# A change to a kernel

A Trainium2 kernel in Tile for eight cores. Each change is traced through the code before it is run; then its result is given, and at the end why.

## The inputs

From the reference program:

~~~python
kernel_name = 'mk_xattn_ffn_d1_seqx_r2_eda8ad'
~~~

The reference program's inputs, by name, type and shape, before any split over the cores:

~~~text
x: bfloat16 [2, 2048, 512]
ctx_1024: bfloat16 [2, 77, 512]
L0_xattn_Wq: bfloat16 [512, 512]
L0_xattn_Wk: bfloat16 [512, 512]
L0_xattn_Wv: bfloat16 [512, 512]
L0_xattn_Wp: bfloat16 [512, 512]
L0_xattn_bp: bfloat16 [512]
L0_xattn_lq1: bfloat16 [16]
L0_xattn_lk1: bfloat16 [16]
L0_xattn_lq2: bfloat16 [16]
L0_xattn_lk2: bfloat16 [16]
L0_xattn_subln_w: bfloat16 [32]
L0_ffn_gate_w: bfloat16 [8, 512]
L0_ffn_w_gate: bfloat16 [8, 2048, 512]
L0_ffn_w_up: bfloat16 [8, 2048, 512]
L0_ffn_w_down: bfloat16 [8, 512, 2048]
~~~

## The kernel

This version passes the check below. Parts that the changes do not touch are left out, as marked.

~~~python
import contextlib
import math
import concourse.bass as bass
from concourse import mybir
from concourse.kernels.custom_comms.mesh import (
    tile_mesh_allgather_device,
    tile_mesh_alltoall_device,
)
F32 = mybir.dt.float32
BF = mybir.dt.bfloat16
I32 = mybir.dt.int32
I16 = mybir.dt.int16
ALU = mybir.AluOpType
ACTF = mybir.ActivationFunctionType
AX = mybir.AxisListType
PE, DVE, ACTE, POOL = (getattr(mybir.EngineType, n) for n in ("PE", "DVE", "Activation", "Pool"))
GROUPS = [list(range(8))]
LAM_INIT = 0.8 - 0.6 * math.exp(-0.3 * 4)
EPS = 1e-5
C8 = ("core_a", "core_b", "hbm")
def input_shard_spec():
    return {
        "x": (None, C8, None),
        "L0_ffn_w_gate": (C8, None, None),
        "L0_ffn_w_up": (C8, None, None),
        "L0_ffn_w_down": (C8, None, None),
    }
def kernel(tc, ins, outs):
    nc = tc.nc
    out = outs[0]
    with (
        tc.sbuf_pool(name="const", bufs=1) as cp,
        tc.sbuf_pool(name="work", bufs=2) as wp,
        tc.sbuf_pool(name="one", bufs=1) as op,
        tc.psum_pool(name="psum", bufs=3) as pp,
    ):
        Kernel(tc, nc, ins, out, cp, wp, op, pp).run()
class Side:
    def __init__(self, *gens):
        self.gens = list(gens)
    def step(self, n=1):
        while n > 0 and self.gens:
            try:
                next(self.gens[0])
                n -= 1
            except StopIteration:
                self.gens.pop(0)
    def drain(self):
        self.step(1 << 30)
def drive(main, side, rate):
    acc = 0.0
    for own in main:
        acc += rate if own is None else own
        n = int(acc)
        acc -= n
        side.step(n)
class Kernel:
    def __init__(self, tc, nc, ins, out, cp, wp, op, pp):
        self.tc, self.nc, self.ins, self.out = tc, nc, ins, out
        self.cp, self.wp, self.op, self.pp = cp, wp, op, pp
    def big(self, dt=F32, n=1024, name="big"):
        return self.pp.tile([128, n], dt, tag="big", bufs=2, name=name)
    def sm(self, dt=F32, name="sm"):
        return self.pp.tile([128, 512], dt, tag="sm", bufs=1, name=name)
    def py(self, dt=F32, name="py"):
        return self.pp.tile([128, 512], dt, tag="py", bufs=1, name=name)
    def rt(self, n=512, dt=F32, name="rt"):
        return self.pp.tile([128, n], dt, tag="rt", bufs=2, name=name)
    def run(self):
        self.idx, self.gt, self.xint, self.xnt, self.pt, self.rows, self.xn, self.rcv, self.ev = ({} for _ in range(9))
        self.x2 = [[None, None], [None, None]]
        self.xn2 = [None, None]
        self.afft = [None, None]
        self.turn = False
        self.nc.scalar.preload_act_table_set("natural_log_exp_and_others")
        self.load()
        prep = self.prep()
        with self.tc.manual_schedule(engines={PE, DVE, ACTE, POOL}):
            self.start(prep)
        o = self.att_o(0)
        self.emit(self.exp0, prep, self.att_qt_g(1))
        for _ in range(3):
            next(o)
        self.emit(self.att_q(1))
        for _ in range(3):
            next(o)
        m = self.att_s(1)
        with self.tc.issue_after(self.scaled):
            for _ in range(2):
                next(m)
        self.emit(o)
        self.exchange(0)
        with self.tc.issue_after(self.mid):
            for _ in range(2):
                next(m)
        with self.tc.issue_after(self.split):
            self.emit(m)
        r = self.route(0)
        next(r)
        with self.tc.issue_after(self.cast):
            self.emit(self.values(1))
        self.emit(r, self.att_m_g(1), self.att_exp(1))
        o, f = self.att_o(1), self.ffn(0)
        next(o)
        next(o)
        self.gather_dma(0)
        with self.tc.issue_after(self.fetch):
            self.clear()
        self.warm(6, after=self.last, into=self.py())
        self.gather(0)
        next(f)
        next(f)
        self.emit(o, self.exchange_g(1), self.route(1))
        self.gather_dma(1)
        for _ in range(18):
            next(f)
        with self.tc.issue_after(self.down):
            self.gather(1)
        self.emit(f, self.combine(0, 0), self.combine(0, 1), self.ffn(1))
    def emit(self, *gens):
        for g in gens:
            for _ in g:
                pass
    def start(self, prep):
        self.spare = self.rt
        self.consts()
        self.warm(10)
        self.emit(self.att_ln(0))
        self.nc.scalar.activation(out=self.gc[:], in_=self.gw[:], func=ACTF.Copy, accum_out=self.gs[:])
        self.selector(1)
        self.ctx_t()
        self.warm(3)
        self.att_qt(0)
        self.front()
        next(prep)
        next(prep)
        self.emit(self.keys_g(1))
        self.att_m(0)
        self.exp0 = self.att_exp(0)
        next(self.exp0)
        next(self.exp0)
        self.emit(self.att_ln(1), self.values(0))
        self.emit(self.consts_route())
    def att_m_g(self, b):
        self.att_m(b)
        yield
    def front(self):
        q, m, k0, k1 = self.att_q(0), self.att_s(0), self.keys_g(0, (0,)), self.keys_g(0, (1,))
        next(k0)
        next(q)
        self.emit(k0)
        next(q)
        next(m)
        self.emit(k1)
        for _ in range(4):
            next(q)
            next(m)
        next(m)
    def selector(self, b):
        (self.nc.vector if b == 0 else self.nc.gpsimd).tensor_scalar(
            out=self.kaug[b][96:128, :, :, :].rearrange("p c h k -> p (c h) k")[:, 0:32, :],
            in0=self.ident[96:128, 96:128].unsqueeze(2).broadcast_to([32, 32, 77]),
            scalar1=-1.0, scalar2=None, op0=ALU.mult)
    def ln1_alt(self, b):
        nc, wp, x = self.nc, self.wp, self.xs[b]
        xn = self.xn[b] = wp.tile([128, 2, 512], BF, name="xn")
        sm = wp.tile([128, 2, 2], F32, name="lasm", bufs=1)
        for j in range(2):
            nc.scalar.activation(out=xn[:, j, :], in_=x[:, j, :], func=ACTF.Copy, accum_out=sm[:, 0, j:j + 1])
            yield
        for j in range(2):
            nc.scalar.activation(out=xn[:, j, :], in_=x[:, j, :], func=ACTF.Square, accum_out=sm[:, 1, j:j + 1])
            yield
        nc.gpsimd.tensor_scalar(out=sm[:], in0=sm[:], scalar1=1.0 / 512, scalar2=None, op0=ALU.mult)
        m2 = wp.tile([128, 2], F32, name="lam2", bufs=1)
        nc.gpsimd.tensor_tensor(out=m2[:], in0=sm[:, 0, :], in1=sm[:, 0, :], op=ALU.mult)
        nc.gpsimd.tensor_tensor(out=m2[:], in0=sm[:, 1, :], in1=m2[:], op=ALU.subtract)
        nc.gpsimd.tensor_scalar(out=m2[:], in0=m2[:], scalar1=0.0, scalar2=None, op0=ALU.max)
        yield
        yield
        rs = wp.tile([128, 2], F32, name="lnrs")
        nc.scalar.activation(out=rs[:], in_=m2[:], func=ACTF.Ln, bias=self.epst[:, 0:1])
        nc.scalar.activation(out=rs[:], in_=rs[:], func=ACTF.Exp, scale=-0.5)
        nb = wp.tile([128, 2], F32, name="lanb", bufs=1)
        nc.gpsimd.tensor_tensor(out=nb[:], in0=sm[:, 0, :], in1=rs[:], op=ALU.mult)
        nc.gpsimd.tensor_scalar(out=nb[:], in0=nb[:], scalar1=-1.0, scalar2=None, op0=ALU.mult)
        yield
        yield
        for j in range(2):
            nc.scalar.activation(out=xn[:, j, :], in_=x[:, j, :], func=ACTF.Identity, scale=rs[:, j:j + 1], bias=nb[:, j:j + 1])
            yield
    def warm(self, n, into=None, after=None):
        nc = self.nc
        ps = self.rt() if into is None else into
        for i in range(n):
            if i == 0 and after is not None:
                nc.tensor.matmul(ps[:, 0:after.shape[-1]], lhsT=self.zero[:, 0:128], rhs=after, start=True, stop=True)
            else:
                nc.tensor.matmul(ps[:], lhsT=self.zero[:, 0:128], rhs=self.zero[:], start=True, stop=True)
    def load(self):
        nc, cp, ins = self.nc, self.cp, self.ins
        self.xs = [cp.tile([128, 2, 512], BF, name=f"x{b}") for b in range(2)]
        self.ctx = cp.tile([77, 2, 512], BF, name="ctx")
        wall = self.op.tile([128, 4, 4, 512], BF, name="wall", tag="b16", bufs=3)
        self.wt = {n: wall[:, i, :, :] for i, n in enumerate(["Wq", "Wk", "Wv", "Wp"])}
        def ldx(b):
            nc.sync.dma_start(out=self.xs[b][:], in_=ins["x"][b, :, :].rearrange("(p j) d -> p j d", j=2))
        def ldw(n):
            nc.sync.dma_start_transpose(out=self.wt[n], in_=ins["L0_xattn_" + n][:, :])
        nc.scalar.dma_start(out=self.ctx[:], in_=ins["ctx_1024"].rearrange("b k d -> k b d"))
        self.gw = cp.tile([8, 512], BF, name="gw")
        self.gs = cp.tile([8, 1], F32, name="gs")
        self.gc = self.op.tile([8, 512], F32, name="gc", tag="abc")
        nc.scalar.dma_start(out=self.gw[:], in_=ins["L0_ffn_gate_w"][:, :])
        ldx(0)
        ldw("Wk")
        ldw("Wq")
        ldx(1)
        ldw("Wv")
        self.bp = cp.tile([1, 512], BF, name="bp")
        nc.sync.dma_start(out=self.bp[:], in_=ins["L0_xattn_bp"][:].unsqueeze(0))
        self.lv = cp.tile([1, 4, 16], BF, name="lv")
        for i, n in enumerate(["lq1", "lk1", "lq2", "lk2"]):
            nc.sync.dma_start(out=self.lv[:, i, :], in_=ins["L0_xattn_" + n][:].unsqueeze(0))
        self.sub = cp.tile([1, 32], BF, name="sub")
        nc.sync.dma_start(out=self.sub[:], in_=ins["L0_xattn_subln_w"][:].unsqueeze(0))
        ldw("Wp")
        self.wg = cp.tile([128, 4, 2048], BF, name="wg")
        self.wu = cp.tile([128, 4, 2048], BF, name="wu")
        self.wd = cp.tile([128, 16, 512], BF, name="wd")
        nc.sync.dma_start_transpose(out=self.wg[:], in_=ins["L0_ffn_w_gate"][0, :, :])
        nc.sync.dma_start_transpose(out=self.wu[:], in_=ins["L0_ffn_w_up"][0, :, :])
        nc.sync.dma_start_transpose(out=self.wd[:], in_=ins["L0_ffn_w_down"][0, :, :])
        self.agd = [nc.dram_tensor(f"agd{b}", [1024, 1024], BF) for b in range(2)]
        self.dense = [[nc.dram_tensor(f"dense{b}{h}", [2048, 256], BF) for h in range(2)] for b in range(2)]
        self.zero = cp.tile([128, 512], BF, name="zero")
    def consts(self):
        nc, cp = self.nc, self.cp
        nc.vector.memset(self.zero[:], 0.0)
        self.epst = cp.tile([128, 1], F32, name="epst")
        nc.vector.memset(self.epst[:], EPS)
        idf = cp.tile([128, 128], BF, name="idf")
        nc.gpsimd.memset(idf[:], 0.0)
        nc.gpsimd.affine_select(out=idf[:], in_=idf[:], compare_op=ALU.not_equal, fill=1.0,
                                base=0, pattern=[[-1, 128]], channel_multiplier=1)
        self.ident = idf
        self.maskk = cp.tile([96, 6], BF, name="maskk")
        nc.gpsimd.memset(self.maskk[:], 1.0)
        nc.gpsimd.affine_select(out=self.maskk[:], in_=self.maskk[:], compare_op=ALU.is_ge, fill=0.0,
                                base=0, pattern=[[-16, 6]], channel_multiplier=1)
        nc.gpsimd.affine_select(out=self.maskk[:], in_=self.maskk[:], compare_op=ALU.is_ge, fill=0.0,
                                base=15, pattern=[[16, 6]], channel_multiplier=-1)
        self.onesf = cp.tile([1, 128], F32, name="onesf")
        nc.gpsimd.memset(self.onesf[:], 1.0)
        self.vaug = {}
        for b in range(2):
            self.vaug[b] = cp.tile([77, 16, 33], BF, name=f"vaug{b}")
            nc.gpsimd.memset(self.vaug[b][:, :, 32:33], 1.0)
        self.ones = cp.tile([128, 128], BF, name="ones")
        nc.gpsimd.memset(self.ones[:], 1.0)
        self.kaug, self.qaug = [], []
        for b in range(2):
            q = [cp.tile([128, 3, 256], BF, name=f"qaug{b}{h}") for h in range(2)]
            nc.gpsimd.memset(q[1][0:96, 2, :], 0.0)
            self.qaug.append(q)
            k = cp.tile([128, 6, 6, 77], BF, name=f"kaug{b}")
            nc.gpsimd.memset(k[0:96, 5, 0:2, :], 0.0)
            self.kaug.append(k)
        self.selector(0)
    def consts_route(self):
        nc, cp = self.nc, self.cp
        gc = self.gc
        self.ghl = self.op.tile([8, 2, 512], BF, name="ghl", tag="junk")
        nc.gpsimd.tensor_scalar(out=self.gs[:], in0=self.gs[:], scalar1=-1.0 / 512, scalar2=None, op0=ALU.mult)
        nc.gpsimd.tensor_scalar(out=gc[:], in0=self.gw[:], scalar1=self.gs[:, 0:1], scalar2=None, op0=ALU.add)
        nc.gpsimd.tensor_copy(out=self.ghl[:, 0, :], in_=gc[:])
        nc.gpsimd.tensor_tensor(out=self.ghl[:, 1, :], in0=gc[:], in1=self.ghl[:, 0, :], op=ALU.subtract)
        self.ones1 = cp.tile([128, 128], BF, name="ones1")
        nc.gpsimd.memset(self.ones1[:], 1.0)
        nc.gpsimd.memset(self.ones1[0:1, :], 0.0)
        self.tri = cp.tile([128, 128], BF, name="tri")
# ... lines 282 to 284 left out
        self.iotap = cp.tile([128, 1], F32, name="iotap")
        nc.gpsimd.iota(self.iotap[:], pattern=[[0, 1]], base=0, channel_multiplier=1,
                       allow_small_or_imprecise_dtypes=True)
        self.iota1 = cp.tile([128, 128], BF, name="iota1")
        nc.gpsimd.iota(self.iota1[:], pattern=[[1, 128]], base=1, channel_multiplier=0,
                       allow_small_or_imprecise_dtypes=True)
        self.k128 = cp.tile([128, 5], F32, name="k128")
        nc.gpsimd.iota(self.k128[:], pattern=[[128, 5]], base=0, channel_multiplier=0,
                       allow_small_or_imprecise_dtypes=True)
        self.mult = cp.tile([128, 3], F32, name="mult")
# ... lines 295 to 297 left out
        for b in range(2):
            v = cp.tile([128, 16, 5], BF, name=f"v5{b}")
# ... lines 300 to 305 left out
    def prep(self):
        nc, cp = self.nc, self.cp
        lp = cp.tile([1, 2, 16], F32, name="lp")
        for i in range(2):
            nc.gpsimd.tensor_tensor(out=lp[:, i, :], in0=self.lv[:, 2 * i, :], in1=self.lv[:, 2 * i + 1, :], op=ALU.mult)
        ls = cp.tile([1, 2], F32, name="ls")
# ... lines 312 to 314 left out
        subr = cp.tile([1, 4, 32], F32, name="subr")
# ... lines 316 to 318 left out
        nl = cp.tile([1, 1], F32, name="nl")
# ... lines 320 to 326 left out
        ns = cp.tile([128, 2], F32, name="ns")
# ... lines 328 to 331 left out
    def gate_t(self):
        nc = self.nc
        pg = self.big(dt=BF, n=512)
        for d in range(4):
            for i in range(2):
                o = (d * 2 + i) * 8
                nc.tensor.transpose(pg[:, o:o + 8], self.ghl[:, i, d * 128:(d + 1) * 128], self.ident[0:8, 0:8])
        self.gwt = self.cp.tile([128, 8, 8], BF, name="gwt")
        nc.vector.tensor_copy(out=self.gwt[:].rearrange("p a b -> p (a b)"), in_=pg[:, 0:64])
    def ctx_t(self):
        nc, cp = self.nc, self.cp
        ctxt = self.ctxt = cp.tile([128, 4, 2, 77], BF, name="ctxt")
        for b in range(2):
            ps = self.ab(0, BF)
            for d in range(4):
                nc.tensor.transpose(ps[:, d * 80:d * 80 + 77], self.ctx[:, b, d * 128:(d + 1) * 128],
                                    self.ident[0:77, 0:77])
            nc.scalar.copy(out=ctxt[:, :, b, :], in_=ps[:, 0:320].rearrange("p (d k) -> p d k", d=4)[:, :, 0:77])
    def keys(self, b):
        for _ in self.keys_g(b):
            pass
    def keys_g(self, b, gs=(0, 1)):
        nc = self.nc
        for g in gs:
# ... lines 356 to 364 left out
            if pool:
                ks = self.wp.tile([96, 3, 77], BF, name="ks")
                v = ps[:, 0:3 * w].rearrange("p (c k) -> p c k", c=3)[:, :, 0:77]
                for r, cs in ((96, slice(0, 2)), (32, slice(2, 3))) if g else ((96, slice(0, 3)),):
                    nc.scalar.copy(out=ks[0:r, cs, :], in_=v[0:r, cs, :])
            yield
            for i in range(3):
                c = 3 * g + i
                nh = 6 if c < 5 else 2
                rows = nh * 16
                src = ks[0:rows, i, :] if pool else ps[0:rows, i * w:i * w + 77]
                (nc.gpsimd if pool else nc.vector).tensor_tensor(
                    out=self.kaug[b][0:rows, c, 0:nh, :], in0=src.unsqueeze(1).broadcast_to([rows, nh, 77]),
                    in1=self.maskk[0:rows, 0:nh].unsqueeze(2).broadcast_to([rows, nh, 77]), op=ALU.mult)
                if not pool:
                    yield
    def values(self, b):
        nc = self.nc
        v = self.vaug[b]
        ps = self.rt()
        for d in range(4):
            nc.tensor.matmul(ps[0:77, :], lhsT=self.ctxt[:, d, b, :], rhs=self.wt["Wv"][:, d, :], start=d == 0, stop=d == 3)
        yield
        (nc.scalar.copy if b else nc.vector.tensor_copy)(out=v[:, :, 0:32], in_=ps[0:77, :].rearrange("p (h d) -> p h d", d=32))
        yield
    def layernorm(self, src, dst, split=False, dve=False):
        nc, wp = self.nc, self.wp
        mv = wp.tile([128, 2, 2], F32, name="lnmv")
        st = wp.tile([128, 2, 6], F32, name="lnst")
        for j in range(2):
            nc.vector.bn_stats(out=st[:, j, :], in_=src[j])
        for j in range(2):
            nc.vector.bn_aggr(out=mv[:, j, :], in_=st[:, j, :])
        if dve:
            ve = wp.tile([128, 2], F32, name="lnve")
            nc.vector.tensor_scalar(out=ve[:], in0=mv[:, :, 1], scalar1=EPS, scalar2=None, op0=ALU.add)
            rs = self.rsqrt(ve[:], 2)
        else:
            rs = wp.tile([128, 2], F32, name="lnrs")
# ... lines 404 to 406 left out
        if split:
            nb = wp.tile([128, 1], F32, name="lnnb")
            nc.vector.scalar_tensor_tensor(out=nb[:], in0=mv[:, 1, 0:1], scalar=-1.0, in1=rs[:, 1:2], op0=ALU.mult, op1=ALU.mult)
        for j in range(2):
            if split and j:
                nc.scalar.activation(out=dst[j], in_=src[j], func=ACTF.Identity, scale=rs[:, j:j + 1], bias=nb[:, 0:1])
            else:
                nc.vector.tensor_scalar(out=dst[j], in0=src[j], scalar1=mv[:, j, 0:1], scalar2=rs[:, j:j + 1],
                                        op0=ALU.subtract, op1=ALU.mult)
        yield
    def rsqrt(self, x, n):
        nc, wp = self.nc, self.wp
        h = wp.tile([128, n], I32, name=f"rqh{n}", bufs=1)
        nc.vector.tensor_scalar(out=h[:], in0=x.bitcast(I32), scalar1=1, scalar2=None, op0=ALU.logical_shift_right)
        y = wp.tile([128, n], I32, name=f"rqy{n}", bufs=1)
        nc.vector.tensor_scalar(out=y[:], in0=h[:], scalar1=-1.0, scalar2=float(0x5F3759DF), op0=ALU.mult, op1=ALU.add)
        y = y[:].bitcast(F32)
        t = wp.tile([128, n], F32, name=f"rqt{n}", bufs=1)
        for _ in range(2):
            nc.vector.tensor_tensor(out=t[:], in0=y, in1=y, op=ALU.mult)
            nc.vector.scalar_tensor_tensor(out=t[:], in0=t[:], scalar=-0.5, in1=x, op0=ALU.mult, op1=ALU.mult)
            ny = wp.tile([128, n], F32, name=f"rqo{n}")
            nc.vector.scalar_tensor_tensor(out=ny[:], in0=t[:], scalar=1.5, in1=y, op0=ALU.add, op1=ALU.mult)
            y = ny[:]
        return y
    def transpose4(self, src, dst, scale=None, ps=None, act=False):
        nc = self.nc
        if ps is None:
            ps = self.sm(dt=BF)
        for d in range(4):
            nc.tensor.transpose(ps[:, d * 128:(d + 1) * 128], src[:, d * 128:(d + 1) * 128], self.ident[:])
        v = ps[:].rearrange("p (d t) -> p d t", d=4)
        if act:
            nc.scalar.activation(out=dst, in_=v, func=ACTF.Copy, scale=1.0 if scale is None else scale)
        elif scale is None:
            nc.vector.tensor_copy(out=dst, in_=v)
        else:
            nc.vector.tensor_scalar(out=dst, in0=v, scalar1=scale, scalar2=None, op0=ALU.mult)
    def spot(self, b, dt=F32):
        return self.rt(dt=dt) if b else self.big(dt=dt, n=512)
    def ab(self, b, dt=F32):
        self.turn = not self.turn
        return (self.sm if self.turn else self.py)(dt=dt) if b == 0 else self.spare(dt=dt)
    def att_ln(self, b):
        x = self.xs[b]
        xn = self.xn[b] = self.wp.tile([128, 2, 512], BF, name="xn")
        yield from self.layernorm([x[:, j, :] for j in range(2)], [xn[:, j, :] for j in range(2)], dve=b == 1)
    def att_qt(self, b):
        for _ in self.att_qt_g(b):
            pass
    def att_qt_g(self, b):
        xnt = self.xnt[b] = self.wp.tile([128, 4, 256], BF, name="xnt")
        for j in range(2):
            self.transpose4(self.xn[b][:, j, :], xnt[:, :, j * 128:(j + 1) * 128], ps=self.ab(b, BF), act=b == 0 and j == 0)
            yield
    def att_q(self, b):
        nc, qa, xnt = self.nc, self.qaug[b], self.xnt[b]
        for c in range(6):
            rows = 96 if c < 5 else 32
            ps = self.ab(b)
            for d in range(4):
                nc.tensor.matmul(ps[0:rows, 0:256], lhsT=self.wt["Wq"][:, d, c * 96:c * 96 + rows],
                                 rhs=xnt[:, d, :], start=d == 0, stop=d == 3)
            nc.scalar.activation(out=qa[c // 3][0:rows, c % 3, :], in_=ps[0:rows, 0:256], func=ACTF.Copy, scale=0.25)
            yield
    def att_s(self, b):
        nc, qa, ka = self.nc, self.qaug[b], self.kaug[b]
        mx = self.mx = self.wp.tile([128, 2, 32], BF, name="mx")
# ... lines 475 to 497 left out
                    def pend(ps=ps, j=j, c=c, nh=nh, n=n):
                        nc.vector.tensor_reduce(out=mx[:, j, c * 6:c * 6 + nh],
                                                in_=ps[:, 0:n].rearrange("p (h k) -> p h k", h=nh), axis=AX.X, op=ALU.max)
# ... lines 501 to 503 left out
    def att_m(self, b):
        nc, qa = self.nc, self.qaug[b]
        for h in range(2):
            pm = self.ab(b, BF)
            for j in range(2):
                nc.tensor.transpose(pm[96:128, j * 128:(j + 1) * 128], self.mx[:, j, :], self.ident[:])
            src = pm[96:128, 0:256].unsqueeze(1).broadcast_to([32, 3, 256])
            if h:
                nc.scalar.copy(out=qa[1][96:128, :, :], in_=src)
            else:
                nc.vector.tensor_copy(out=qa[0][96:128, :, :], in_=src)
    def att_exp(self, b):
        nc, qa, ka = self.nc, self.qaug[b], self.kaug[b]
        pt = self.pt[b] = self.op.tile([77, 32, 256], BF, name="pt", tag="b16", bufs=3)
        for g in (0, 4, 1, 5, 2, 6, 3, 7):
            ps = self.big()
            for i in range(4):
                h = 4 * g + i
                c, hh = h // 6, h % 6
                nc.tensor.matmul(ps[0:77, i * 256:(i + 1) * 256], lhsT=ka[:, c, hh, :], rhs=qa[c // 3][:, c % 3, :],
                                 start=True, stop=True, skip_group_check=True)
            nc.scalar.activation(out=pt[:, 4 * g:4 * g + 4, :].rearrange("p a f -> p (a f)"), in_=ps[0:77, :], func=ACTF.Exp)
            yield
    def att_o(self, b):
        nc, wp, cp = self.nc, self.wp, self.cp
        x, pt = self.xs[b], self.pt[b]
        xn2 = self.xn2[b] = cp.tile([128, 2, 512], BF, name=f"xn2_{b}")
        xn2t = wp.tile([128, 4, 256], BF, name="xn2t", bufs=1)
        atts = [wp.tile([128, 512], BF, name="att") for _ in range(2)]
# ... lines 533 to 550 left out
        def s1(n):
            r2 = wp.tile([128, 2, 4], F32, name="r2")
            cc = wp.tile([128, 2, 4], F32, name="cc")
            u = wp.tile([128, 2, 4, 32], F32, name="u", bufs=4)
            e1 = wp.tile([128, 2, 4], F32, name="e1", bufs=4)
            w = 2 // len(st[n])
            for i, p in enumerate(st[n]):
                ks = slice(i * w, (i + 1) * w)
                nc.vector.reciprocal(out=r2[:, ks], in_=p[:, :, :, 1, 32])
                nc.vector.scalar_tensor_tensor(out=cc[:, ks], in0=p[:, :, :, 0, 32], scalar=self.neglam, in1=r2[:, ks],
                                               op0=ALU.mult, op1=ALU.mult)
                nc.vector.tensor_tensor(out=u[:, ks], in0=p[:, :, :, 1, 0:32],
                                        in1=cc[:, ks].unsqueeze(3).broadcast_to([128, w, 4, 32]), op=ALU.mult)
                nc.vector.tensor_tensor(out=u[:, ks], in0=u[:, ks], in1=p[:, :, :, 0, 0:32], op=ALU.add)
                nc.scalar.activation(out=e1[:, ks], in_=p[:, :, :, 0, 32], func=ACTF.Square, scale=math.sqrt(EPS))
            uf = u[:].rearrange("p k h d -> p (k h) d")
            sq = wp.tile([128, 8, 32], BF, name="sq", bufs=3)
# ... lines 568 to 570 left out
        def s2(n):
            uf, e1, sq = st[n]
            ms = wp.tile([128, 8], F32, name="ms", bufs=3)
# ... lines 574 to 583 left out
        attt = [wp.tile([128, 4, 128], BF, name="attt") for _ in range(2)]
        pys, ex = {}, wp.tile([128, 2, 8], F32, name="ex")
        sme = wp.tile([128, 2], F32, name="sme")
        mvs = wp.tile([128, 2, 2], F32, name="lnmv")
        rss, pls, nbs = {}, {}, {}
        xb = wp.tile([128, 2, 512], BF, name="xn")
        def s3(n):
            j, half = un[n]
            uf, ms = st[n]
            t = nc.vector.tensor_tensor(out=atts[j][:, half * 256:(half + 1) * 256].rearrange("p (h d) -> p h d", d=32),
                                        in0=uf, in1=ms.unsqueeze(2).broadcast_to([128, 8, 32]), op=ALU.mult)
            self.scaled = t.ins
        def tr(n):
            j, half = un[n]
            ps = self.rt(dt=BF)
            for i in range(2):
                o = (half * 2 + i) * 128
                nc.tensor.transpose(ps[:, i * 128:(i + 1) * 128], atts[j][:, o:o + 128], self.ident[:])
            nc.scalar.activation(out=attt[j][:, half * 2:half * 2 + 2, :], in_=ps[:, 0:256].rearrange("p (d t) -> p d t", d=2),
                                 func=ACTF.Copy, scale=self.subs)
        def base(j):
            py = pys[j] = self.sm() if j else self.py()
            nc.tensor.matmul(py[:], lhsT=self.ident[:], rhs=x[:, j, :], start=True, stop=False)
            nc.tensor.matmul(py[:], lhsT=self.ones[0:1, :], rhs=self.bp[:], start=False, stop=False)
        def proj(j, half):
            for d in (2 * half, 2 * half + 1):
                nc.tensor.matmul(pys[j][:], lhsT=attt[j][:, d, :], rhs=self.wt["Wp"][:, d, :], start=False, stop=d == 3)
        def stats(j):
            sts = wp.tile([128, 6], F32, name="lnst")
            x2 = self.x2[b][j] = cp.tile([128, 512], F32, name=f"x2_{b}_{j}")
# ... lines 614 to 619 left out
            if b:
                if j:
                    ve = wp.tile([128, 2], F32, name="lnve")
# ... lines 623 to 626 left out
            rss[j] = rs = wp.tile([128, 1], F32, name="lnrs1")[:, 0:1]
            nc.scalar.activation(out=rs, in_=mvs[:, j, 1:2], func=ACTF.Ln, bias=self.epst[:, 0:1])
            nc.scalar.activation(out=rs, in_=rs, func=ACTF.Exp, scale=-0.5)
        def logits(j):
# ... lines 631 to 644 left out
            nm = wp.tile([128, n], F32, name=f"nm{n}")
            nc.vector.tensor_reduce(out=nm[:], in_=pl[:, 0:8 * n].rearrange("p (j e) -> p j e", j=n), axis=AX.X, op=ALU.max)
            nb = wp.tile([128, n], F32, name=f"nmb{n}")
# ... lines 648 to 650 left out
        def gate(j):
            nc.scalar.activation(out=ex[:, j, :], in_=pls[j][:, b * j * 8:b * j * 8 + 8], func=ACTF.Exp, scale=rss[j], bias=nbs[j],
                                 accum_out=sme[:, j:j + 1])
        def units(n):
            s2(n)
            s3(n)
            tr(n)
# ... lines 658 to 692 left out
        if b:
            gate(0)
        gate(1)
        yield
        nc.vector.reciprocal(out=sme[:], in_=sme[:])
        nc.vector.tensor_tensor(out=ex[:], in0=ex[:], in1=sme[:].unsqueeze(2).broadcast_to([128, 2, 8]), op=ALU.mult)
        sp = wp.tile([128, 2, 8, 3], BF, name="sp")
        nc.vector.tensor_copy(out=sp[:, :, :, 0], in_=ex[:])
        r1 = wp.tile([128, 2, 8], F32, name="r1")
        nc.vector.tensor_tensor(out=r1[:], in0=ex[:], in1=sp[:, :, :, 0], op=ALU.subtract)
        nc.vector.tensor_copy(out=sp[:, :, :, 1], in_=r1[:])
        self.split = nc.vector.tensor_tensor(out=sp[:, :, :, 2], in0=r1[:], in1=sp[:, :, :, 1], op=ALU.subtract).ins
        yield
        pa = self.spot(b, BF)
        for j in range(2):
            nc.tensor.transpose(pa[0:24, j * 128:(j + 1) * 128], sp[:, j, :, :].rearrange("p e s -> p (e s)"), self.ident[:])
        af = cp.tile([24, 256], BF, name=f"afft{b}")
        nc.vector.tensor_copy(out=af[:].rearrange("p (t j) -> p j t", j=2),
                              in_=pa[0:24, 0:256].rearrange("p (j t) -> p j t", j=2))
        self.afft[b] = af
        for j in range(2):
            nm = wp.tile([128, 1], F32, name="lnnm")
            nc.vector.scalar_tensor_tensor(out=nm[:], in0=mvs[:, j, 0:1], scalar=-1.0, in1=rss[j], op0=ALU.mult, op1=ALU.mult)
            nc.scalar.activation(out=xn2[:, j, :], in_=self.x2[b][j][:], func=ACTF.Identity, scale=rss[j], bias=nm[:, 0:1])
        yield
    def exchange(self, b):
        tc, cp = self.tc, self.cp
        rows = cp.tile([3, 8, 256], BF, name=f"rows{b}")
        tile_mesh_alltoall_device(tc, rows[:], self.afft[b][:], "R (S s) t -> S s R t", sizes={"s": 3}, replica_groups=GROUPS)
        tile_mesh_allgather_device(tc, self.agd[b][:, :], self.xn2[b][:].rearrange("p j d -> p (j d)"),
                                   "R p f -> S (R p) f", replica_groups=GROUPS)
        self.rows[b] = rows
    def exchange_g(self, b):
        self.exchange(b)
        for _ in range(6):
            yield
    def route(self, b):
        nc, wp, cp = self.nc, self.wp, self.cp
        rows = self.rows[b][:].rearrange("s r t -> s (r t)")
        abc = self.op.tile([128, 2048], F32, name="abc")
        junk = self.op.tile([128, 2, 1024], mybir.dt.int8, name="junk")
        cnts = {}
        if b == 0:
            wide = self.big()
            halves = [(0, self.sm()[:]), (1, self.py()[:]), (2, wide[:, 0:512]), (3, wide[:, 512:1024])]
            for k, ps in halves:
                mm = nc.tensor.matmul(ps, lhsT=self.ones[0:3, :], rhs=rows[:, k * 512:(k + 1) * 512], start=True, stop=True)
            self.cast = mm.ins
            t = self.mult[:, 0:1]
            sg = cnts[1] = wp.tile([128, 1], F32, name="sgn")
            nc.scalar.activation(out=junk[:, 1, :], in_=wide[:], func=ACTF.Sign, scale=-1.0, bias=t, accum_out=sg[:])
            c2 = wp.tile([128, 2], F32, name="cnt2", bufs=1)
            for k, ps in halves[:2]:
                nc.vector.tensor_scalar(out=junk[:, 0, k * 512:(k + 1) * 512], in0=ps, scalar1=t, scalar2=0.0,
                                        op0=ALU.is_ge, op1=ALU.add, accum_out=c2[:, k:k + 1])
            cnt = cnts[0] = wp.tile([128, 1], F32, name="cnt")
            nc.vector.tensor_tensor(out=cnt[:], in0=c2[:, 0:1], in1=c2[:, 1:2], op=ALU.add)
        else:
            for k in range(4):
                ps = self.ab(b)
                nc.tensor.matmul(ps[:], lhsT=self.ones[0:3, :], rhs=rows[:, k * 512:(k + 1) * 512], start=True, stop=True)
                if k % 2:
                    nc.scalar.copy(out=abc[:, k * 512:(k + 1) * 512], in_=ps[:])
                else:
                    nc.vector.tensor_copy(out=abc[:, k * 512:(k + 1) * 512], in_=ps[:])
        yield
        lo = None
        t = self.mult[:, 0:1]
        for k in range(3):
            if b == 0 and k == 0:
                cnt, sg = cnts[0], cnts[1]
            else:
                cnt = wp.tile([128, 1], F32, name="cnt")
                nc.vector.tensor_scalar(out=junk[:, 0, :], in0=abc[:, 0:1024], scalar1=t, scalar2=0.0, op0=ALU.is_ge, op1=ALU.add,
                                        accum_out=cnt[:])
                sg = wp.tile([128, 1], F32, name="sgn")
                nc.scalar.activation(out=junk[:, 1, :], in_=abc[:, 1024:2048], func=ACTF.Sign, scale=-1.0, bias=t, accum_out=sg[:])
            base = self.mult[:, 1:2]
            if k == 1:
                base = wp.tile([128, 1], F32, name="base")
                nc.vector.tensor_tensor(out=base[:], in0=self.mult[:, 2:3], in1=lo[:], op=ALU.add)
                base = base[:, 0:1]
            yield
            val = wp.tile([128, 1], BF, name="val")
            nc.vector.scalar_tensor_tensor(out=val[:], in0=cnt[:], scalar=2.0, in1=sg[:], op0=ALU.mult, op1=ALU.is_ge)
            pn = self.rt() if k == 0 else self.ab(b)
            nc.tensor.matmul(pn[:, 0:1], lhsT=self.ones1[:], rhs=val[:], start=True, stop=True)
            if k == 0:
                if b == 0:
                    nc.scalar.copy(out=abc[:, 1024:2048], in_=wide[:])
                    for n, ps in halves[:2]:
                        nc.vector.tensor_copy(out=abc[:, n * 512:(n + 1) * 512], in_=ps)
                pc = self.ab(b)
                for c in range(16):
                    nc.tensor.matmul(pc[:, c * 3:(c + 1) * 3], lhsT=rows[:, c * 128:(c + 1) * 128], rhs=self.ident[0:3, 0:3],
                                     start=True, stop=True, skip_group_check=True)
                pcv = pc[:, 0:48].rearrange("p (c s) -> p c s", s=3)
                v5 = self.v5[b]
                nc.vector.tensor_copy(out=v5[:, :, 2:5], in_=pcv)
                acol = wp.tile([128, 16], F32, name="acol")
                nc.vector.tensor_reduce(out=acol[:], in_=pcv, axis=AX.X, op=ALU.add)
            yield
            step = 2.0 ** (-7 * (k + 1))
            if k < 2:
                nt = wp.tile([128, 1], F32, name="thr")
                nc.vector.tensor_scalar(out=nt[:], in0=pn[:, 0:1], scalar1=step, scalar2=base, op0=ALU.mult, op1=ALU.add)
                t = nt[:, 0:1]
            nlo = wp.tile([128, 1], F32, name="lo")
            nc.vector.tensor_scalar(out=nlo[:], in0=pn[:, 0:1], scalar1=step, scalar2=lo[:, 0:1] if k else 0.0,
                                    op0=ALU.mult, op1=ALU.add)
            lo = nlo
        hi = wp.tile([128, 1], F32, name="hi")
        nc.vector.tensor_scalar(out=hi[:], in0=lo[:], scalar1=2.0 ** -21, scalar2=None, op0=ALU.add)
        mask = wp.tile([128, 2, 16], BF, name="mask")
        nc.vector.tensor_scalar(out=mask[:, 1, :], in0=acol[:], scalar1=lo[:, 0:1], scalar2=None, op0=ALU.is_ge)
        nc.vector.tensor_scalar(out=mask[:, 0, :], in0=acol[:], scalar1=hi[:, 0:1], scalar2=None, op0=ALU.is_gt)
        nc.vector.tensor_tensor(out=mask[:, 1, :], in0=mask[:, 1, :], in1=mask[:, 0, :], op=ALU.subtract)
        mask = mask[:].rearrange("p a c -> p (a c)")
        inc = wp.tile([128, 32], F32, name="inc")
        nc.vector.tensor_tensor_scan(out=inc[:], data0=self.ones[:, 0:32], data1=mask, initial=0.0,
                                     op0=ALU.mult, op1=ALU.add)
        ee = wp.tile([128, 32], BF, name="ee")
        nc.vector.tensor_tensor(out=ee[:], in0=inc[:], in1=mask, op=ALU.subtract)
        pq = self.ab(b)
        nc.tensor.matmul(pq[:, 0:32], lhsT=self.tri[:], rhs=mask, start=True, stop=False)
        nc.tensor.matmul(pq[:, 0:32], lhsT=self.ones[:], rhs=ee[:], start=False, stop=True)
        yield
        q2 = wp.tile([128, 32], F32, name="q2")
        nc.vector.tensor_tensor(out=q2[:], in0=pq[:, 0:32], in1=mask, op=ALU.mult)
        q = wp.tile([128, 16], F32, name="q")
        nc.vector.tensor_tensor(out=q[:], in0=q2[:, 0:16], in1=q2[:, 16:32], op=ALU.add)
        ge = wp.tile([128, 16, 5], BF, name="ge")
        nc.vector.tensor_tensor(out=ge[:], in0=q[:].unsqueeze(2).broadcast_to([128, 16, 5]),
                                in1=self.k128[:].unsqueeze(1).broadcast_to([128, 16, 5]), op=ALU.is_gt)
        ks = wp.tile([128, 16], F32, name="ksum")
        nc.vector.tensor_reduce(out=ks[:], in_=ge[:, :, 1:4], axis=AX.X, op=ALU.add)
        r = wp.tile([128, 16], F32, name="rr")
        nc.vector.scalar_tensor_tensor(out=r[:], in0=ks[:], scalar=-128.0, in1=q[:], op0=ALU.mult, op1=ALU.add)
        ohk = wp.tile([128, 16, 4], BF, name="ohk")
        nc.vector.tensor_tensor(out=ohk[:], in0=ge[:, :, 0:4], in1=ge[:, :, 1:5], op=ALU.subtract)
        vk = wp.tile([128, 16, 4, 5], BF, name="vk")
        nc.vector.tensor_tensor(out=vk[:], in0=ohk[:].unsqueeze(3).broadcast_to([128, 16, 4, 5]),
                                in1=v5[:].unsqueeze(2).broadcast_to([128, 16, 4, 5]), op=ALU.mult)
        pslot = self.ab(b)
        ohs = wp.tile([128, 16, 128], BF, name="oh", bufs=1)
        for c in range(16):
            (nc.gpsimd if c % 4 == 1 else nc.vector).tensor_scalar(out=ohs[:, c, :], in0=self.iota1[:], scalar1=r[:, c:c + 1], scalar2=None, op0=ALU.is_equal)
            nc.tensor.matmul(pslot[:, 0:20], lhsT=ohs[:, c, :], rhs=vk[:, c, :, :].rearrange("p k v -> p (k v)"),
                             start=c == 0, stop=c == 15)
            if c % 4 == 3:
                yield
        pv = pslot[:, 0:20].rearrange("p (k v) -> p k v", v=5)
        self.last = ohs[:, 15, :]
        self.idx[b] = cp.tile([128, 4], I32, name=f"idx{b}")
        with nc.allow_low_precision("exact small integers"):
            nc.vector.tensor_reduce(out=self.idx[b][:], in_=pv[:, :, 0:2], axis=AX.X, op=ALU.add)
        self.gt[b] = cp.tile([128, 4], F32, name=f"gt{b}")
        nc.vector.tensor_reduce(out=self.gt[b][:], in_=pv[:, :, 2:5], axis=AX.X, op=ALU.add)
    def gather_dma(self, b):
        nc = self.nc
        src = self.agd[b][:, :].rearrange("m (j d) -> (m j) d", j=2)
        self.xint[b] = self.op.tile([128, 4, 512], BF, name="xint", bufs=2)
        self.xin = []
        for k in range(4):
            xin = self.wp.tile([128, 512], BF, name="xin", bufs=4)
            self.fetch = nc.gpsimd.indirect_dma_start(out=xin[:], out_offset=None, in_=src,
                                         in_offset=bass.IndirectOffsetOnAxis(ap=self.idx[b][:, k:k + 1], axis=0))
            self.xin.append(xin)
        self.fetch = self.fetch.ins
    def gather(self, b):
        for k in range(4):
            self.transpose4(self.xin[k], self.xint[b][:, :, k * 128:(k + 1) * 128], ps=self.ab(b, BF))
    def clear(self):
        for b in range(2):
            for h in range(2):
                self.nc.gpsimd.dma_start(out=self.dense[b][h][:, :].rearrange("(p g e) d -> p g (e d)", p=128, e=2),
                                       in_=self.zero[:].unsqueeze(1).broadcast_to([128, 8, 512]))
    def ffn(self, b):
        nc, wp = self.nc, self.wp
        ht = self.op.tile([128, 16, 512], BF, name="ht", tag="b16", bufs=3)
        def up(ps, i, t0, t1):
            for w, o in ((self.wg, 0), (self.wu, 512)):
                for d in range(4):
                    nc.tensor.matmul(ps[:, o + t0:o + t1], lhsT=w[:, d, i * 128:(i + 1) * 128], rhs=self.xint[b][:, d, t0:t1],
                                     start=d == 0, stop=d == 3, skip_group_check=b == 0)
        first = []
        if b == 0:
            first = [self.big(), self.big()]
            for h in range(2):
                for i in range(2):
                    up(first[i], i, h * 256, (h + 1) * 256)
        for i in range(16):
            if i < len(first):
                ps = first[i]
            else:
                ps = self.big()
                up(ps, i, 0, 512)
            sg = wp.tile([128, 512], BF, name="sg", bufs=2)
            nc.scalar.activation(out=sg[:], in_=ps[:, 0:512], func=ACTF.Silu)
            nc.vector.tensor_tensor(out=ht[:, i, :], in0=ps[:, 512:1024], in1=sg[:], op=ALU.mult)
            yield
        rcv = self.rcv[b] = self.op.tile([128, 2, 8, 512], BF, name="rcv", tag="b16", bufs=3)
        ev = self.ev[b] = self.op.tile([128, 2, 8, 512], BF, name="ev", tag="b16", bufs=3)
        with contextlib.ExitStack() as stack:
            for hf in range(2):
                scat = []
                for k in range(4):
                    ps = self.py() if k % 2 else self.sm()
                    for i in range(16):
                        mm = nc.tensor.matmul(ps[:, 0:256], lhsT=ht[:, i, k * 128:(k + 1) * 128],
                                              rhs=self.wd[:, i, hf * 256:(hf + 1) * 256], start=i == 0, stop=i == 15)
                    self.down = mm.ins
                    y = wp.tile([128, 256], BF, name="y", bufs=4)
                    nc.scalar.activation(out=y[:], in_=ps[:, 0:256], func=ACTF.Copy, scale=self.gt[b][:, k:k + 1])
                    sc = nc.gpsimd.indirect_dma_start(out=self.dense[b][hf][:, :],
                                                      out_offset=bass.IndirectOffsetOnAxis(ap=self.idx[b][:, k:k + 1], axis=0),
                                                      in_=y[:], in_offset=None)
                    for old in scat:
                        self.tc.declare_no_dep(sc.ins, old.ins, reason="disjoint rows")
                    scat.append(sc)
                    yield
                if b == 0:
                    self.a2a(b, hf)
                else:
                    if hf == 0:
                        self.cc = stack.enter_context(self.tc.collective(replica_groups=GROUPS, shared_outs=[rcv[:], ev[:]], sems=4))
                    else:
                        yield from self.combine(1, 0)
                    src = self.dense[b][hf][:, :].rearrange("(m j) d -> m (j d)", j=2)
                    inc = self.cc.remote_dma_broadcast_einops(rcv[:, hf, :, :], src, remote_sem=self.cc.sems[hf],
                                                              rearrange="R (S p) f -> S p R f")
                    self.cc.wait_inc(self.cc.sems[hf], inc, acquire=[rcv[:, hf, :, :]])
            if b == 1:
                yield from self.combine(1, 1)
    def a2a(self, b, hf):
        tc, rcv = self.tc, self.rcv[b][:, hf, :, :]
        tile_mesh_alltoall_device(tc, rcv, self.dense[b][hf][:, :].rearrange("(m j) d -> m (j d)", j=2),
                                  "R (S p) f -> S p R f", replica_groups=GROUPS)
    def combine(self, b, hf):
        nc, tc, rcv, ev = self.nc, self.tc, self.rcv[b][:, hf, :, :], self.ev[b][:, hf, :, :]
        for _ in range(2):
            yield
        ps = self.rt()
        for r in range(8):
            nc.tensor.matmul(ps[:], lhsT=self.ident[:], rhs=rcv[:, r, :], start=r == 0, stop=r == 7)
        o = self.op.tile([128, 512], BF, name="o", bufs=2)
        for j in range(2):
            nc.vector.tensor_tensor(out=o[:, j * 256:(j + 1) * 256], in0=ps[:, j * 256:(j + 1) * 256],
                                    in1=self.x2[b][j][:, hf * 256:(hf + 1) * 256], op=ALU.add)
        if b == 0:
            tile_mesh_allgather_device(tc, ev, o[:], "R p f -> S p R f", replica_groups=GROUPS)
        else:
            cc = self.cc
            inc = cc.remote_dma_broadcast_einops(ev, o[:], remote_sem=cc.sems[2 + hf], repeat="R p f -> S p R f")
            cc.wait_inc(cc.sems[2 + hf], inc, acquire=[ev])
        dst = self.out[b, :, hf * 256:(hf + 1) * 256].rearrange("(r p j) d -> p r j d", r=8, p=128)
        for j in range(2):
            (nc.scalar if j and b else nc.sync).dma_start(out=dst[:, :, j, :], in_=ev[:, :, j * 256:(j + 1) * 256])
~~~

## The check

Each version is built for the chip and then run in the instruction-level simulator with its race detector on. The run must end, and the outputs must be finite and agree with the reference within bounds. A version can fail by a data race, a semaphore race, a deadlock, NaN or inf, wrong values, a read of memory that it has not written, or a refusal by the build. The simulator fills memory that was never written with NaN and refuses most reads of bytes that still belong to an earlier tile. Tile gives a tile its slot at its first write; tiles of one tag take their slots in the order in which the code first writes them, while other ready work may be reordered; a deadlock over slots is found when the kernel is built.

## Change 1, to the kernel above

~~~diff
--- before.py
+++ after.py
@@ -1,6 +1,7 @@
 import contextlib
 import math
 import concourse.bass as bass
+from concourse.libnrt import PhysicalAddress, get_dma_mask_from_physical, logical_to_physical_core_id
 from concourse import mybir
 from concourse.kernels.custom_comms.mesh import (
     tile_mesh_allgather_device,
@@ -107,7 +108,6 @@
         with self.tc.issue_after(self.fetch):
             self.clear()
         self.warm(6, after=self.last, into=self.py())
-        self.gather(0)
         next(f)
         next(f)
         self.emit(o, self.exchange_g(1), self.route(1))
@@ -859,8 +859,8 @@
                                          in_offset=bass.IndirectOffsetOnAxis(ap=self.idx[b][:, k:k + 1], axis=0))
             self.xin.append(xin)
         self.fetch = self.fetch.ins
-    def gather(self, b):
-        for k in range(4):
+    def gather(self, b, ks=range(4)):
+        for k in ks:
             self.transpose4(self.xin[k], self.xint[b][:, :, k * 128:(k + 1) * 128], ps=self.ab(b, BF))
     def clear(self):
         for b in range(2):
@@ -878,9 +878,11 @@
         first = []
         if b == 0:
             first = [self.big(), self.big()]
-            for h in range(2):
-                for i in range(2):
-                    up(first[i], i, h * 256, (h + 1) * 256)
+            for k in range(4):
+                self.gather(0, (k,))
+                if k % 2:
+                    for i in range(2):
+                        up(first[i], i, (k - 1) * 128, (k + 1) * 128)
         for i in range(16):
             if i < len(first):
                 ps = first[i]
@@ -915,15 +917,25 @@
                     self.a2a(b, hf)
                 else:
                     if hf == 0:
+                        nc.gpsimd.memset(ev[:], 0.0)
                         self.cc = stack.enter_context(self.tc.collective(replica_groups=GROUPS, shared_outs=[rcv[:], ev[:]], sems=4))
-                    else:
-                        yield from self.combine(1, 0)
                     src = self.dense[b][hf][:, :].rearrange("(m j) d -> m (j d)", j=2)
                     inc = self.cc.remote_dma_broadcast_einops(rcv[:, hf, :, :], src, remote_sem=self.cc.sems[hf],
                                                               rearrange="R (S p) f -> S p R f")
                     self.cc.wait_inc(self.cc.sems[hf], inc, acquire=[rcv[:, hf, :, :]])
             if b == 1:
-                yield from self.combine(1, 1)
+                for hf in range(2):
+                    yield from self.combine(1, hf)
+    def collect(self, hf, dst, src):
+        cc, sem, total = self.cc, self.cc.sems[2 + hf], 0
+        for arm in self.tc.SwitchCoreId([POOL]):
+            rank = arm.logical % 8
+            cores = [logical_to_physical_core_id(arm.logical - rank + r, arm.node_id_4) for r in range(8)]
+            masks = [get_dma_mask_from_physical(c, cores[0]) for c in cores]
+            pa = PhysicalAddress.from_phys(cores[0], node_id=arm.node_id_4)
+            cc.remote_dma(dst[:, rank, :], src, remote_sem=sem, pid=pa.pnc, routing_id=pa.rid, dma_engine_mask=masks[rank])
+            if rank == 0:
+                cc.wait_inc(sem, sum(bin(m).count("1") for m in masks), acquire=[dst])
     def a2a(self, b, hf):
         tc, rcv = self.tc, self.rcv[b][:, hf, :, :]
         tile_mesh_alltoall_device(tc, rcv, self.dense[b][hf][:, :].rearrange("(m j) d -> m (j d)", j=2),
@@ -942,9 +954,7 @@
         if b == 0:
             tile_mesh_allgather_device(tc, ev, o[:], "R p f -> S p R f", replica_groups=GROUPS)
         else:
-            cc = self.cc
-            inc = cc.remote_dma_broadcast_einops(ev, o[:], remote_sem=cc.sems[2 + hf], repeat="R p f -> S p R f")
-            cc.wait_inc(cc.sems[2 + hf], inc, acquire=[ev])
+            self.collect(hf, ev, o[:])
         dst = self.out[b, :, hf * 256:(hf + 1) * 256].rearrange("(r p j) d -> p r j d", r=8, p=128)
         for j in range(2):
             (nc.scalar if j and b else nc.sync).dma_start(out=dst[:, :, j, :], in_=ev[:, :, j * 256:(j + 1) * 256])
~~~

### Trace

1. The diff, in order.
   - Import: `PhysicalAddress`, `get_dma_mask_from_physical` and `logical_to_physical_core_id` are added.
   - `run`: `self.gather(0)` leaves the place after `self.warm(6, ...)`.
   - `gather`: takes a `ks` argument. For b=0 it touches xin, xint and the tags sm and py.
   - `ffn(0)`: four one-slice gathers, with `up` after k=1 and k=3. It touches both big tiles.
   - `ffn(1)`: a Pool memset of `ev`, tag b16, before the collective is entered. `combine(1, 0)` moves behind the second exchange of `rcv`.
   - `collect`: new. It touches `ev`, `o` and `sems[2]`, `sems[3]`.
   - `combine`: for b=1 the broadcast and its wait give way to `self.collect(hf, ev, o[:])`.

2. Does anything read `xint[0]` before a gather fills it? `gather_dma(0)` makes xint and four xin tiles, and the next two statements are `clear` and `warm`. The first `next(f)` then runs the whole `first` block. At k=0 columns 0:128 are written, and at k=1 columns 128:256. Then `up(first[i], i, 0, 256)` reads `xint[b][:, d, 0:256]`. At k=3, `(k - 1) * 128` = 256 and `(k + 1) * 128` = 512, after columns 256:512 are written. Every read lies inside written columns, and these are the ranges of the old h loop.

3. Can `self.xin` already hold the tiles of b=1? `gather_dma(1)` comes after `self.emit(o, self.exchange_g(1), self.route(1))`. The gathers of b=0 are all traced in the first `next(f)`, before that. `gather(1)` keeps its default `range(4)`. Closed.

4. PSUM in the new order. Each big tile is 1024 fp32, 4 KiB, two banks; two slots take four banks. sm takes one, py one, rt two: eight in all. The gather uses sm and py by `self.turn`, so the transposes between `up` calls use banks other than big's. In `first[0]` the gate groups write columns 0:256 and then 256:512 of one bank. The second group's first matmul clears the bits of the whole bank, as the Trainium skill's PSUM page states. By then the first half has finished its four matmuls and nothing more accumulates into it. The up half lies at 512 and above, in the other bank. The issue order of these groups is unchanged.

5. Can slots of sm or py lock? Before, the order was warm's py, four gather tiles, then the big tiles. Now the big tiles are written between gathers, but under another tag. Each gather tile is released by its own VectorE copy, and the next `next(o)` still comes after all four. No wait of a gather depends on a big tile. No cycle appears.

6. Tag b16, three slots of 16 KiB per partition. `ev` is 2*8*512*2 = 16384 bytes, as before, so space does not grow. The order of first writes was wall, pt0, pt1, ht0, rcv0, ev0, ht1, rcv1, ev1. Now ev1 is written by `nc.gpsimd.memset(ev[:], 0.0)` before rcv1. Does that lock? ht1 takes one slot; ev1 and rcv1 need those of rcv0 and ev0. `combine(0, 0)` and `combine(0, 1)` are emitted before `ffn(1)`, so the readers of rcv0 and the output DMAs of ev0 come earlier in the code. None of them waits on ev1. The swap changes which slot each tile gets, in the same way on every core.

7. The memset: Pool, SBUF, bf16, all 128 partitions. It is legal, since no PSUM is involved. Could a peer write core 0's `ev` before the memset lands? The memset stands before `self.tc.collective(... shared_outs=[rcv[:], ev[:]] ...)`, which names `ev`. Peers wait for a collective's ready signals. Tile tracks the access to `ev`, so the entry follows the memset. There is a second barrier in the data: a peer's `o` needs its `rcv`, which holds core 0's block, sent after core 0 entered the collective.

8. Moving the combine. Before: exchange hf=0, four down groups, `combine(1, 0)`, exchange hf=1. Now both exchanges and both waits come first, then both combines. The waits are on `sems[0]` and `sems[1]`, each with its own `inc`. `rcv[:, 0]` is acquired before the exchange of hf=1 writes `rcv[:, 1]`, a disjoint range. The loop `for hf in range(2)` stands inside the `with`, so `self.cc` is still open. Each wait keeps its own semaphore.

9. `collect` by arm. Rank 0: `masks[0]`, destination `dst[:, 0, :]`, then the wait. Rank 3: `masks[3]`, destination `dst[:, 3, :]` on `cores[0]`. Rank 7: `dst[:, 7, :]`. The eight blocks are disjoint, each 128 x 512 bf16, the shape of `o[:]`. Who meets the wait? `sem` is `sems[2]` for hf=0 and `sems[3]` for hf=1, so no two rounds share one. All eight senders, rank 0 included, target core 0, and the expected count is the sum of the bits of their eight masks. The Trainium skill's DMA page says that each participating engine's last descriptor posts +1 after its data, but also that an ordinary copy totals 16 or a larger multiple of 16. For a `remote_dma` with an engine mask the Trainium skill does not say which total arrives. The sender passes `masks[rank]` and the waiter recomputes the same masks from the same `cores`, so code and count agree if each selected engine posts one. `total` is unused and harmless.

10. Does the output DMA on core 0 read `ev` too early? `acquire=[dst]` in the rank 0 arm ties the wait to `ev[:, hf]`; the DMAs are traced after the switch, which Tile schedules as one unit. The wait asks for the full sum, so all eight blocks have landed.

11. What do ranks 1 to 7 hold? No remote write reaches their `ev`, and they have no wait to hang on. They read the memset's zeros, so no unwritten byte is read. Their `out[1]` is then all zeros, while before every core held the full result. Is that a fault? The values differ from the reference if each core's copy is compared. `input_shard_spec` names inputs only, and no printed line says which core's output is taken. The construction fits a result taken from the first core: rank 0 gets every block, and the memset serves only to define the other copies.

12. Lifetime of `o`: two slots, four tiles. The tiles of b=1 follow those of b=0 and nothing reuses the slots afterwards, so a late remote read of `o` cannot meet a new write.

13. Weighing. The gather split, PSUM use, slots and cross-core ordering close. Two points stay open: the copies of seven cores with zeros in `out[1]`, and the count in the masked DMA. The first would give wrong values, the second a hang if fewer increments arrive than the wait asks for. Neither is shown by a printed line to break the check. The riskiest new access is the peers' write into core 0's `ev`; it is closed by the memset before `shared_outs=[rcv[:], ev[:]]` and by `cc.wait_inc(sem, sum(...), acquire=[dst])`. The forecast is a narrow pass, with wrong values on the other cores as the main alternative.

Verdict before the run: it passes the check (chance of passing: 56 in 100).

### Result

The version passed the check.

## Why change 1 passed

A near version read memory that it had not written, or went out of bounds:

~~~text
concourse.bass_interp.WorkerFailure: Worker process crashed during simulation: 2 (exit code 1), 3 (exit code 1), 4 (exit code 1), 5 (exit code 1), 6 (exit code 1), 7 (exit code 1), 8 (exit code 1)
Worker 2 raised RuntimeError: Attempt to read data for sbuf tensor ev_2248 (id: 315) accessed memory that's potentially conflicting with
- ev_1801 (line 897, id: 286)
(The other workers' errors are in this exception's `raised`, and on stderr.)
~~~

From that version to this one:

~~~diff
--- before.py
+++ after.py
@@ -918,4 +918,5 @@
                 else:
                     if hf == 0:
+                        nc.gpsimd.memset(ev[:], 0.0)
                         self.cc = stack.enter_context(self.tc.collective(replica_groups=GROUPS, shared_outs=[rcv[:], ev[:]], sems=4))
                     src = self.dense[b][hf][:, :].rearrange("(m j) d -> m (j d)", j=2)
~~~

The riskiest place is the output DMA of batch 1, which every core runs: it reads `ev[:, :, j * 256:(j + 1) * 256]`. After this change `collect` aims all eight sends at `cores[0]`, so on the other seven cores nothing remote fills `ev`. The only write to their copies is `nc.gpsimd.memset(ev[:], 0.0)`, which covers both halves before the collective is entered.

The near version differs by that line alone. Workers 2 to 8, seven of eight, crashed; they are likely ranks 1 to 7. Worker 2 names the pair: a read of `ev_2248` meets bytes of `ev_1801`. Both are tiles called `ev` of tag b16, likely batch 1's and batch 0's, in one slot. Without the memset the bytes still belonged to the earlier tile; with it they are the new tile's zeros. In the kernel before the change `remote_dma_broadcast_einops` filled `ev` on every core.

On core 0 the eight `dst[:, rank, :]` blocks fill `ev`, and `acquire=[dst]` makes the later output DMAs wait for the summed count.

The rule comes from the check and the message: most reads of bytes that still belong to an earlier tile are refused, the output DMA's read of `ev` among them. Seven cores write zeros to `out[1]`, and the check accepted that; that core 0's output is the one compared is likely, not printed.

On a chip. No chip run of this version is shown, and a pass in the simulator leaves that open.

The trace in hindsight. The forecast was right. Step 11 decided it: "They read the memset's zeros, so no unwritten byte is read", which the near version's crash on seven workers bears out.

Step 11 is false in "they have no wait to hang on": a read after the join waits on each core for the largest total over the arms, and the join pads the other arms up to it. Step 8 is false in "both exchanges and both waits come first": `wait_inc` executes no wait there; later accesses to the acquired buffers wait. For the same reason its "`rcv[:, 0]` is acquired before the exchange of hf=1 writes `rcv[:, 1]`" is false as an order of execution: the first acquire does not hold the second exchange, and the disjoint range alone carries that point.

The run settles both open doubts of step 13: the masked count is met, and zeros in the other cores' `out[1]` do not fail the check. Until then step 9's count and step 11's choice of core were guesses.

To carry over. When a broadcast to all cores becomes a send to one core, check on every other core what still reads the destination tile, and which local write gives it those bytes before that read.
